# A change to a kernel

A Trainium2 kernel in raw Bass. Each change is traced through the code before it is run; then its result is given, and at the end why.

## The inputs

The reference program's inputs, by name, type and shape:

~~~text
x: float32 [3125, 256]
src: int32 [103125]
dst: int32 [103125]
edge_attr_8: float32 [103125, 8]
edge_weight: float32 [103125]
L0_gnn_Wq: float32 [256, 256]
L0_gnn_Wk: float32 [256, 256]
L0_gnn_Wv: float32 [256, 256]
L0_gnn_Wo: float32 [256, 256]
L0_ffn_router_w1: float32 [256, 128]
L0_ffn_router_b1: float32 [128]
L0_ffn_router_w2: float32 [128, 6]
L0_ffn_router_b2: float32 [6]
L0_ffn_expert_w1: float32 [6, 256, 256]
L0_ffn_expert_b1: float32 [6, 256]
L0_ffn_expert_w2: float32 [6, 256, 256]
L0_ffn_expert_b2: float32 [6, 256]
L0_ffn_expert_w3: float32 [6, 256, 256]
L0_ffn_expert_b3: float32 [6, 256]
L1_gnn_weight: float32 [256, 256]
L1_gnn_attn_l: float32 [4, 64]
L1_gnn_attn_r: float32 [4, 64]
L1_ffn_Wr: float32 [256, 8]
L1_ffn_br: float32 [8]
L1_ffn_W1: float32 [8, 256, 256]
L1_ffn_b1: float32 [8, 256]
L1_ffn_g1: float32 [8, 256]
L1_ffn_be1: float32 [8, 256]
L1_ffn_m1: float32 [8, 256]
L1_ffn_v1: float32 [8, 256]
L1_ffn_W2: float32 [8, 256, 256]
L1_ffn_b2: float32 [8, 256]
L1_ffn_g2: float32 [8, 256]
L1_ffn_be2: float32 [8, 256]
L1_ffn_m2: float32 [8, 256]
L1_ffn_v2: float32 [8, 256]
L1_ffn_Wo: float32 [8, 256, 256]
L1_ffn_bo: float32 [8, 256]
L2_gnn_W: float32 [2, 128, 256]
L2_gnn_b: float32 [2, 128]
L2_gnn_a: float32 [2, 256]
L2_ffn_weight: float32 [256, 256]
L2_ffn_bias: float32 [256]
L3_gnn_W: float32 [256, 256]
L3_gnn_b: float32 [256]
L3_ffn_gamma: float32 [256]
L3_ffn_beta: float32 [256]
L3_ffn_Wr: float32 [256, 8]
L3_ffn_br: float32 [8]
L3_ffn_W1: float32 [8, 256, 512]
L3_ffn_b1: float32 [8, 512]
L3_ffn_W2: float32 [8, 512, 256]
L3_ffn_b2: float32 [8, 256]
~~~

## The kernel

This version passes the check below. Parts that the changes do not touch are left out, as marked.

~~~python
import concourse.bass as bass
from concourse import mybir
from contextlib import ExitStack
fp32 = mybir.dt.float32
i32 = mybir.dt.int32
bf16 = mybir.dt.bfloat16
ALU = mybir.AluOpType
ACT = mybir.ActivationFunctionType
AX = mybir.AxisListType
P = 128
N = 3125
F = 256
E = 103125
TILES = -(-N // P)
NP = TILES * P
GROUP = 5
GROUPS = TILES // GROUP
# ... lines 18 to 22 left out
    def sb(self, name, shape, dt=fp32):
        return self.ctx.enter_context(self.nc.sbuf_tensor(f"{self.name}_{name}", shape, dt))
    def ps(self, name, shape, dt=fp32):
        return self.ctx.enter_context(self.nc.psum_tensor(f"{self.name}_{name}", shape, dt))
    def sem(self, name):
        self.sems.append(self.nc.alloc_semaphore(f"{self.name}_{name}"))
        return self.sems[-1]
# ... lines 30 to 36 left out
def rows_at(ap):
    return bass.IndirectOffsetOnAxis(ap=ap, axis=0)
def projection_phase(nc, name, ident_dram, a_dram, w_drams, out_drams, res_dram=None, bias_dram=None,
# ... lines 40 to 42 left out
    cuts = [(n, min(n + 512, row)) for n in range(0, row, 512)]
    own_res = res_dram is not None and res_dram is not a_dram
    with ExitStack() as ctx:
        s = Scope(nc, ctx, name)
        ident = s.sb("ident", [P, P])
        w = s.sb("w", [P, 2, row])
        bias = s.sb("bias", [P, row]) if bias_dram is not None else None
# ... lines 50 to 56 left out
        epsb = s.sb("epsb", [P, 1])
# ... lines 58 to 84 left out
        add_more, vector_group = beside(s) if beside else (None, None)
# ... lines 86 to 88 left out
        with nc.Block() as block:
# ... lines 90 to 204 left out
            def _(dve):
# ... lines 206 to 242 left out
                def take(g, t):
# ... lines 244 to 248 left out
                    if bias is None and res is not None and res_dram is not None:
                        dve.tensor_tensor(to, src, res[:, at, :], ALU.add).then_inc(tile_out, 1)
                    elif bias is None:
                        dve.tensor_copy(to, src).then_inc(tile_out, 1)
# ... lines 253 to 256 left out
                    else:
                        dve.tensor_tensor(to, src, bias[:], ALU.add).then_inc(tile_out, 1)
# ... lines 259 to 269 left out
                for g in range(GROUPS):
# ... lines 271 to 279 left out
                    if vector_group:
# ... lines 281 to 287 stand in the diff
    KC = 2 if deep else MB
    halves = [(0, 3), (3, GROUP)]
    routed = len(router) == 4
    with ExitStack() as ctx:
        s = Scope(nc, ctx, name)
        ident = s.sb("ident", [P, P])
# ... lines 294 to 308 left out
        bn = [[s.sb(f"bn{i}{j}", [P, Ex, m]) for j in range(4)] if len(act) == 6 else None
              for i, (m, act) in enumerate(zip(sizes, hidden_act))]
# ... lines 311 to 313 left out
        epsb = s.sb("epsb", [P, 2])
# ... lines 315 to 319 left out
        mixed = s.sb("mixed", [P, GROUP, F])
        mean = s.sb("mean", [P, GROUP, F // MIX])
# ... lines 322 to 332 left out
        before = s.sb("before", [P, Ex, Ex])
# ... lines 334 to 350 left out
        features_loaded = s.sem("features_loaded")
        weights_loaded = s.sem("weights_loaded")
        pool_set = s.sem("pool_set")
        bn_ready = s.sem("bn_ready")
        bn_std = s.sem("bn_std")
# ... lines 356 to 378 left out
        expert_out = s.sem("expert_out")
# ... lines 380 to 385 stand in the diff
        norms = 2 if inner_norm else 1
        exps = 2 if gate == "softmax_top2_softmax" else 1
        n_bn = sum(b is not None for b in bn)
# ... lines 389 to 406 left out
        feature_loads = [(to[:], of) for to, of in by_feature]
        with nc.Block() as block:
            @block.sync
            def _(sp):
# ... lines 411 to 413 left out
                for to, of in feature_loads:
                    sp.dma_start(to, of, allow_slow_non_contiguous=True).then_inc(features_loaded, 16)
# ... lines 416 to 437 left out
            def _(pool):
                pool.memset(epsb[:, 0:1], EPS)
                pool.memset(epsb[:, 1:2], 1e-3)
                pool.iota(steps[:], [[-1, Ex], [1, Ex]], base=0, channel_multiplier=0)
                pool.drain().then_inc(pool_set, 1)
# ... lines 443 to 462 stand in the diff
                    act.wait_ge(turned, g + 2)
# ... lines 464 to 470 left out
                    if routed:
                        for i, (t0, t1) in enumerate(halves):
                            act.wait_ge(router_hidden, 2 * g + i + 1)
                            act.activation(rh[:, t0 * P:t1 * P], pA[:, i, 0:(t1 - t0) * P], ACT.Relu,
                                           bias=rb1[:, 0:1]).then_inc(router_act, 1)
                for i in range(exps):
# ... lines 477 to 482 stand in the diff
                        for layer, m_n in enumerate(sizes):
                            to = (h1, h2)[layer]
                            for t0, t1 in halves:
# ... lines 486 to 493 left out
            def _(pe):
# ... lines 495 to 521 left out
                with pe.Fori(0, GROUPS) as g:
                    pe.wait_ge(hidden_ready, HID * g + 1)
                    j = 0
                    for e in range(Ex):
# ... lines 526 to 553 left out
                        for b, (t0, t1) in enumerate(banks):
                            pe.wait_ge(hidden_ready, HID * g + (done[len(sizes) - 1, 0 if t1 <= 3 else 1] + 1))
# ... lines 556 to 566 left out
            def _(dve):
                def by_tile(v):
                    return v.rearrange("p (t a) -> p t a", a=1).to_broadcast([P, TILES, MIX])
# ... lines 570 to 573 left out
                dve.tensor_reduce(mix_top[:], score[:], AX.X, ALU.max)
                dve.drain()
                dve.tensor_tensor(score[:], score[:], by_tile(mix_top[:]), ALU.subtract).then_inc(mix_shifted, 1)
# ... lines 577 to 583 stand in the diff
                        if b is not None:
                            g_, be_, m_, sd_ = b
# ... lines 586 to 588 left out
                            dve.tensor_tensor(hb[i][:], hb[i][:], m_[:], ALU.subtract)
                            dve.drain()
                            dve.tensor_tensor(hb[i][:], hb[i][:], hs[i][:], ALU.mult)
# ... lines 592 to 599 stand in the diff
                dve.reciprocal(mix_top[:], mix_top[:])
                dve.drain()
                dve.tensor_tensor(alpha[:], alpha[:], by_tile(mix_top[:]), ALU.mult)
                dve.drain()
                def mix(g):
                    tiles = slice(g * GROUP, (g + 1) * GROUP)
                    dve.tensor_tensor(mixed[:].rearrange("p t (h d) -> p t h d", h=MIX),
                                      right[:, tiles, 0:F].rearrange("p t (h d) -> p t h d", h=MIX),
# ... lines 608 to 614 stand in the diff
                    dve.tensor_tensor(xh, xh, mean[:].rearrange("p t (a d) -> p t a d", a=1)
                                      .to_broadcast([P, GROUP, MIX, F // MIX]), ALU.add)
# ... lines 617 to 622 stand in the diff
                        for t in range(GROUP):
                            dve.bn_stats(stats[:, t, :], of[:, t, :])
# ... lines 625 to 649 left out
                for i in range(exps):
# ... lines 651 to 667 left out
                    dve.tensor_tensor(z2[:], z[:], wide(top), ALU.subtract).then_inc(shifted, 1)
# ... lines 669 to 702 left out
REGION = NP + PAIR
SLABS = 3
# ... lines 705 to 711 stand in the diff
    KC = 2 if deep else MB
# ... lines 713 to 719 stand in the diff
    exps = 2 if gate == "softmax_top2_softmax" else 1
    with ExitStack() as ctx:
        s = Scope(nc, ctx, name)
        ident = s.sb("ident", [P, P])
# ... lines 724 to 727 left out
        if slab:
            hw, slabs, x, weight_slabs, slab_bias = slab
# ... lines 730 to 748 left out
        epsb = s.sb("epsb", [P, 1])
# ... lines 750 to 792 left out
        xs = s.sb("xs", [P, 2, ROW])
# ... lines 794 to 808 left out
        part = s.sb("part", [P, 2, 1])
# ... lines 810 to 820 left out
        base_ready = s.sem("base_ready")
# ... lines 822 to 827 stand in the diff
        var_ready = s.sem("var_ready")
# ... lines 829 to 854 left out
        pool_waited = s.sem("pool_waited")
# ... lines 856 to 877 left out
        def blocks_of(eng, run, loaded=None):
            for e in range(Ex):
                if loaded:
                    eng.wait_ge(loaded[e], 16)
                    eng.sem_inc(weights_used, 1)
# ... lines 883 to 895 left out
        with nc.Block() as block:
            @block.sync
            def _(sp):
                def store_base(g):
                    sp.dma_start(rows(out_dram, g, GROUP * P), x[:, tiles_of(g), :]).then_inc(base_stored, 16)
                def load_slab(j):
                    if j >= SLABS:
                        sp.wait_ge(slab_summed, j - SLABS + 1)
                    sp.dma_start(slabs[:, j % SLABS, :], weight_slabs[j, :, :]).then_inc(slab_loaded[j % SLABS], 16)
# ... lines 905 to 925 left out
                for e in range(Ex):
                    sp.dma_start(wc[:, e], w3[e].rearrange("(k p) n -> p k n", p=P)).then_inc(late_loaded[e], 16)
# ... lines 928 to 930 left out
                else:
# ... lines 932 to 937 stand in the diff
                sp.wait_ge(scattered, 16 * 2 * TILES)
# ... lines 939 to 945 left out
                sp.wait_ge(all_added, 1)
# ... lines 947 to 956 stand in the diff
                pool.iota(nodes[:], [[-P, TILES]], base=NP - 1, channel_multiplier=-1)
                pool.iota(beyond[:], [[0, 1]], base=1, channel_multiplier=1, allow_small_or_imprecise_dtypes=True)
                pool.drain().then_inc(pool_set, 1)
                pool.sem_inc(xs_turned, 1)
                pool.sem_inc(plain_ready, 1)
                pool.sem_inc(xs_read, 1)
                pool.dma_start(primed[:], ident_dram[0:1, :]).then_inc(ys_stored, 16)
                def wait_apart(sem, value):
                    pool.wait_ge(sem, value)
                    pool.sem_inc(pool_waited, 1)
                for g in range(PARTS):
                    wait_apart(place_ready, g + 1)
                    for t in range(*parts[g]):
                        for c in range(2):
                            pool.indirect_dma_start(out=sorted_dram, in_=xn[:, t, :], in_offset=None,
                                                    out_offset=rows_at(place_i[:, c, t:t + 1])).then_inc(scattered, 16)
                wait_apart(plan_ready, 1)
                wait_apart(base_stored, 16 * GROUPS)
                with pool.Fori(0, block_total(pool) + 1) as j:
                    wait_apart(ys_ready, j + 1)
                    for c in range(2):
                        pool.indirect_dma_start(out=out_dram, in_=ys[:, c, :], in_offset=None,
                                                out_offset=rows_at(target[:, c:c + 1]), compute_op=ALU.add,
# ... lines 980 to 983 left out
                pool.sem_inc(all_added, 1)
            @block.scalar
            def _(act):
                act.wait_ge(pool_set, 1)
# ... lines 988 to 992 left out
                for step in range(PARTS + 1):
                    if step < PARTS:
                        n = size(step)
# ... lines 996 to 1002 stand in the diff
                        if step > 0:
                            act.wait_ge(logits_ready, step)
# ... lines 1005 to 1007 left out
                        if routed:
                            for i, (t0, t1) in enumerate(halves(step)):
# ... lines 1010 to 1016 stand in the diff
                act.wait_ge(plan_ready, 1)
                def run(e, b):
                    for j in range(HID):
                        act.wait_ge(hidden_product, b * HID + (j + 1))
                        if j < MB:
                            to, bias = h1[:, j, :], ha[:, e, j:j + 1]
                        else:
                            to, bias = h2[:, j - MB, :], hb[:, e, j - MB:j - MB + 1]
                        act.activation(to, pA[j][:, 0:PAIR], act_1, bias=bias).then_inc(hidden_ready, 1)
                blocks_of(act, run)
            @block.tensor
            def _(pe):
                if not slab:
                    pe.wait_ge(const_loaded, 16 * len(consts))
                pe.wait_ge(pool_set, 1)
# ... lines 1032 to 1040 left out
                def route_group(g):
                    pe.wait_ge(xT_ready, g + 1)
                    if routed:
                        for i, (t0, t1) in enumerate(halves(g)):
                            for k in range(2):
                                last = nc.tensor.matmul(pA[i][:, 0:(t1 - t0) * P], rw1[:, k, :],
                                                        all_xT[:, k, t0 * P:t1 * P], start=(k == 0), stop=(k == 1))
                            last.then_inc(router_hidden, 1)
                        pe.wait_ge(router_act, HALVES[g + 1])
                    if g > 1:
                        pe.wait_ge(logits_read, g - 1)
                    for t in range(size(g)):
                        logits = pA[2 + g % 2][:, t * Ex:(t + 1) * Ex]
                        if routed:
                            last = nc.tensor.matmul(logits, rh[:, t * P:(t + 1) * P], rw2[:], start=True, stop=True)
                        else:
                            for k in range(2):
                                last = nc.tensor.matmul(logits, all_xT[:, k, t * P:(t + 1) * P], rw[:, k, :],
                                                        start=(k == 0), stop=(k == 1))
                    last.then_inc(logits_ready, 1)
                def count_group(g):
                    pe.wait_ge(best_ready, g + 1)
                    if g > 0:
                        pe.wait_ge(place_ready, g)
                    pairs = both[:, 0:size(g), :].rearrange("p t e -> p (t e)")
# ... lines 1066 to 1072 stand in the diff
                        pe.wait_ge(value_ready, j - 1)
# ... lines 1074 to 1083 stand in the diff
                            if j == t1 + 1:
                                turn_group(g)
                            elif j == t1 + 2:
                                route_group(g)
                            elif j == t1 + 3:
# ... lines 1089 to 1095 stand in the diff
                    count_group(PARTS - 1)
                    pe.wait_ge(value_ready, TILES)
# ... lines 1098 to 1110 left out
                def run(e, b):
                    pe.wait_ge(xs_ready, b + 1)
                    for m in range(MB):
                        for k in range(2):
                            last = nc.tensor.matmul(pA[m][:, 0:PAIR], wa[:, e, k, m * P:(m + 1) * P], xT[:, k, :],
                                                    start=(k == 0), stop=(k == 1))
                        last.then_inc(hidden_product, 1)
                    pe.wait_ge(xs_loaded, b * 16 + 32)
                    turn()
                    if deep:
                        pe.wait_ge(hidden_ready, b * HID + MB)
                        for m in range(2):
                            for k in range(2):
                                last = nc.tensor.matmul(pA[MB + m][:, 0:PAIR], wb[:, e, k, m * P:(m + 1) * P], h1[:, k, :],
                                                        start=(k == 0), stop=(k == 1))
                            last.then_inc(hidden_product, 1)
                    pe.wait_ge(hidden_ready, b * HID + HID)
                    pe.wait_ge(plain_ready, b * 2 + 1)
                    for a in range(2):
                        for k in range(KC):
                            last = nc.tensor.matmul(pX[:, (a + 1) * 512:(a + 1) * 512 + F], last_h[:, k, a * P:(a + 1) * P],
                                                    wc[:, e, k, :], start=(k == 0), stop=(k == KC - 1))
                        last.then_inc(out_product, 1)
# ... lines 1134 to 1139 left out
            def _(dve):
                def norm(g):
                    at, n = parts[g][0], size(g)
                    if not slab:
                        dve.wait_ge(x_loaded[at // GROUP], 16)
                    for i in range(norms):
                        of = x if i == 0 else xn
                        for t in range(n):
                            dve.bn_stats(stats[:, t, :], of[:, at + t, 0:F])
                        dve.drain()
                        for t in range(n):
                            last = dve.bn_aggr(mv[:, t, :], stats[:, t, :])
                        last.then_inc(var_ready, 1)
                        dve.wait_ge(std_ready, norms * g + i + 1)
                        dve.reciprocal(rstd[:, 0:n], std[:, 0:n])
                        dve.drain()
                        for t in range(n):
                            last = dve.tensor_scalar(xn[:, at + t, 0:F], of[:, at + t, 0:F], mv[:, t, 0:1],
                                                     rstd[:, t:t + 1], ALU.subtract, ALU.mult)
                        if i == 1:
                            dve.drain()
                            every = [P, n, F]
                            mine = xn[:, of_part(g), 0:F]
                            dve.tensor_tensor(mine, mine, gamma[:].rearrange("p (a n) -> p a n", a=1).to_broadcast(every), ALU.mult)
                            dve.drain()
                            last = dve.tensor_tensor(mine, mine, beta[:].rearrange("p (a n) -> p a n", a=1).to_broadcast(every),
                                                     ALU.add)
                        last.then_inc(xn_ready, 1)
                        dve.drain()
                def choose(g):
# ... lines 1170 to 1176 left out
                    dve.tensor_tensor(z, pA[2 + g % 2][:, 0:n * Ex].rearrange("p (t e) -> p t e", e=Ex),
                                      rb[:].rearrange("p (a e) -> p a e", a=1).to_broadcast(wide), ALU.add).then_inc(logits_read, 1)
# ... lines 1179 to 1225 left out
                def put(g):
                    mine, n = of_part(g), size(g)
                    spot = spot_all[:, 0:n]
                    dve.wait_ge(prefix_ready, g + 1)
                    for t in range(n):
                        dve.tensor_tensor(offset[:, t + 1, :], offset[:, t, :], pS[:, 256 + t * Ex:256 + (t + 1) * Ex], ALU.add)
                        dve.drain()
                    dve.tensor_tensor(spot, offset[:, 0:n, :], pS[:, 0:n * Ex].rearrange("p (t e) -> p t e", e=Ex),
                                      ALU.add)
                    dve.drain()
                    dve.tensor_copy(offset[:, 0, :], offset[:, n, :])
                    if g == PARTS - 1:
                        dve.drain()
                        dve.tensor_tensor(number[:], offset[:, 0, :], regionf[:], ALU.subtract)
                        dve.drain()
                        dve.tensor_copy(rows_of[:], number[:])
                        dve.drain().then_inc(rows_counted, 1)
                    for c in range(2):
                        dve.tensor_tensor(picked[:, c, mine, :], best[:, c, mine, :], spot, ALU.mult)
                    dve.drain()
                    dve.tensor_reduce(place[:, :, mine], picked[:, :, mine, :], AX.X, ALU.add)
                    dve.drain()
                    dve.tensor_copy(place_i[:, :, mine], place[:, :, mine])
                    dve.drain().then_inc(place_ready, 1)
# ... lines 1250 to 1287 left out
                dve.wait_ge(pool_set, 1)
# ... lines 1289 to 1299 left out
                if slab:
                    dve.wait_ge(slab_bias_loaded, 16)
                    for j in range(TILES):
                        take_slab(j)
# ... lines 1304 to 1317 stand in the diff
                    for step in range(PARTS + 2):
                        if step < PARTS:
                            norm(step)
# ... lines 1321 to 1325 left out
                def copy_turned(b):
                    dve.wait_ge(xs_turned, b + 2)
                    dve.tensor_copy(xT[:].rearrange("p k n -> p (k n)"), pX[:, 0:2 * PAIR]).then_inc(xs_ready, 1)
                    dve.tensor_copy(side[:], xs[:, :, F:ROW]).then_inc(xs_read, 1)
# ... lines 1330 to 1347 left out
                def run(e, b):
                    share_out(b)
                    weigh(e)
                    copy_turned(b + 1)
                    for a in range(2):
                        dve.wait_ge(out_product, b * 2 + (a + 1))
                        dve.tensor_tensor(plain[:, a, :], pX[:, (a + 1) * 512:(a + 1) * 512 + F], bc[:, e, :], ALU.add)\
                            .then_inc(plain_ready, 1)
                    dve.drain()
                dve.memset(plain[:], 0.0)
                dve.memset(part[:], 0.0)
                dve.tensor_scalar(aimed[:], beyond[:, 0:1].to_broadcast([P, 2]), float(NP - 1), None, ALU.add)
                dve.drain()
                dve.wait_ge(weights_loaded, 16 * len(weights))
# ... lines 1362 to 1378 stand in the diff
                     "top2_softmax", a[p + "W1"], ACT.Gelu, a[p + "b1"], None, None, a[p + "W2"], a[p + "b2"],
                     inner_norm=(a[p + "gamma"], a[p + "beta"]), slab=slab)
R = 8
SETS = 4
LAG = 2
SLOTS = 64
MAIN = SLOTS // R
ALL_TILES = TILES + 3
N_EXTRA, EXTRA_BASE = 0, 1
NODE, START, DEGREE, TARGET = 0, 1, 2, 3
EDGE_ROWS = -(-E // P)
BUCKETS = P
HEADS = 8
HD = F // HEADS
MSG = HEADS * (HD + 1)
STATE = MSG + HEADS
EDGE = 1 + HEADS
# ... lines 1396 to 1398 left out
def find_edges(nc, s, perm, edges_dram, edges):
    slot = s.sb("edge_slot", [P, SLOTS])
    degree = s.sb("edge_degree", [P, TILES])
    pen = s.sb("edge_pen", [P, GROUP, SLOTS])
    slot_set = s.sem("edge_slot_set")
    edges_loaded = [s.sem(f"edges_loaded{g}") for g in range(GROUPS)]
    def gather(pool):
        pool.iota(slot[:], [[1, SLOTS]], base=0, channel_multiplier=0, allow_small_or_imprecise_dtypes=True)\
            .then_inc(slot_set, 1)
        for k in range(TILES):
            pool.indirect_dma_start(out=edges[:, k].rearrange("p s c -> p (s c)"), out_offset=None, in_=edges_dram,
                                    in_offset=rows_at(perm[:, k, START:START + 1])).then_inc(edges_loaded[k // GROUP], 16)
    def compute(dve, g):
        if g == 0:
            dve.tensor_copy(degree[:], perm[:, 0:TILES, DEGREE])
            dve.wait_ge(slot_set, 1)
# ... lines 1415 to 1422 left out
        bias = edges[:].bitcast(fp32)[:, mine, :, 1:EDGE]
# ... lines 1424 to 1431 left out
        before = s.sb("before", [P, P])
# ... lines 1433 to 1452 left out
        run = s.sb("run", [P, BUCKETS, TILES])
# ... lines 1454 to 1460 left out
        spare = s.sb("spare", [P, 3, 4], i32)
# ... lines 1462 to 1466 left out
        ident = s.sb("ident", [P, P])
# ... lines 1468 to 1473 left out
        epsb = s.sb("epsb", [P, 1])
# ... lines 1475 to 1483 left out
        pool_set = s.sem("pool_set")
# ... lines 1485 to 1776 left out
        weight = [s.sb(f"weight{k}", [P, R, HEADS]) for k in range(SETS)]
# ... lines 1778 to 1782 left out
        ident = s.sb("ident", [P, P])
# ... lines 1784 to 1805 left out
        pool_waited = s.sem("pool_waited")
# ... lines 1807 to 1814 left out
        bias = edges[:].bitcast(fp32).rearrange("p t s c -> p (t s) c")
        source = edges[:].rearrange("p t s c -> p (t s) c")
# ... lines 1817 to 1998 left out
        weight = s.sb("weight", [P, 2, HEADS])
# ... lines 2000 to 2009 left out
        pool_waited = s.sem("pool_waited")
# ... lines 2011 to 2104 left out
def own_rows(nc, s, loaded, state_dram, place, natural):
# ... lines 2106 to 2108 left out
    def gather(pool):
        for k in range(TILES):
            pool.indirect_dma_start(out=raw[:, k, :], out_offset=None, in_=state_dram[0:NP, :],
                                    in_offset=rows_at(place[:, k:k + 1])).then_inc(loaded[k // GROUP], 16)
# ... lines 2113 to 2123 left out
                          inv[:].rearrange("p t (h a) -> p t h a", a=1).to_broadcast([P, GROUP, HEADS, HD]), ALU.mult)
        dve.drain().then_inc(ready, 1)
# ... lines 2126 to 2146 stand in the diff
    def compute(dve, g):
        if g == 0:
            dve.tensor_copy(degf[:], natural[:, :, 1])
            dve.memset(low[:, TILES:SLOT_TILES, :], NOWHERE)
            dve.memset(high[:, TILES:SLOT_TILES, :], 0.0)
            dve.memset(weight[:, TILES:SLOT_TILES, :], 0.0)
            dve.drain()
            dve.wait_ge(slot_set, 1)
            dve.tensor_tensor(valid[:], slot[:].rearrange("p (a s) -> p a s", a=1).to_broadcast([P, TILES, SLOTS]),
                              degf[:].rearrange("p (t a) -> p t a", a=1).to_broadcast([P, TILES, SLOTS]), ALU.is_lt)
        if g == GROUPS - 2:
            dve.wait_ge(link_loaded, 16 * TILES)
            dve.tensor_scalar(part[:], link[:, :, :, 0], P - 1, None, ALU.bitwise_and)
            dve.drain()
            dve.tensor_copy(low[:, real, :], part[:])
            dve.drain()
            dve.tensor_scalar(part[:], link[:, :, :, 0], 7, None, ALU.logical_shift_right)
            dve.scalar_tensor_tensor(low[:, real, :], low[:, real, :], -NOWHERE, valid[:], ALU.add, ALU.mult)
            dve.drain()
            dve.tensor_copy(high[:, real, :], part[:])
# ... lines 2167 to 2177 stand in the diff
    TURNS = -(-BOTH // CHUNK)
    with ExitStack() as ctx:
        s = Scope(nc, ctx, name)
        ident = s.sb("ident", [P, P])
        ident16 = s.sb("ident16", [P, P], bf16)
        iota = s.sb("iota", [P, P])
# ... lines 2184 to 2201 left out
        pool_set = s.sem("pool_set")
# ... lines 2203 to 2209 left out
        row_turned = s.sem("row_turned")
# ... lines 2211 to 2216 stand in the diff
                    run(two * 2 + v, v)
            if PAIRS % 2:
                run(PAIRS - 1, 0)
        with nc.Block() as block:
            @block.sync
            def _(sp):
                sp.dma_start(ident[:], a["ident"]).then_inc(const_loaded, 16)
# ... lines 2224 to 2234 left out
                sp.wait_ge(slab_stored, 16 * PAIRS + 32)
                sp.wait_ge(row_stored, 16 * PAIRS + 16)
            @block.gpsimd
            def _(pool):
                pool.iota(iota[:], [[1, P]], base=0, channel_multiplier=0, allow_small_or_imprecise_dtypes=True)
                pool.drain().then_inc(pool_set, 1)
                pool.sem_inc(pairs_summed, AHEAD)
                pool.sem_inc(row_read, 1)
                pool.sem_inc(row_stored, 16)
                pool.sem_inc(slab_stored, 32)
                pool.wait_ge(at_loaded, 32)
                for k in range(TILES):
# ... lines 2247 to 2252 stand in the diff
                dve.wait_ge(const_loaded, 16)
                dve.wait_ge(pool_set, 1)
# ... lines 2255 to 2262 left out
                def pick(i):
                    dve.tensor_copy(picked[:], slots[:, :, bass.ds(i * 2, 2), :]).then_inc(slots_picked, 1)
# ... lines 2265 to 2313 left out
            def _(act):
# ... lines 2315 to 2329 left out
                act.sem_inc(pairs_read, 2)
# ... lines 2331 to 2337 left out
        part = s.sb("part", [P, 1], i32)
# ... lines 2339 to 2343 left out
        source = s.sb("source", [P, 1], i32)
        weight = s.sb("weight", [P, 1])
# ... lines 2346 to 2354 left out
        pool_waited = s.sem("pool_waited")
        def rows_at(ap):
            return bass.IndirectOffsetOnAxis(ap=ap, axis=0)
# ... lines 2358 to 2431 left out
def edge_phase(nc, name, h, number, cells_of, x_dram, out_dram):
    HEADS = 2
    HD = F // HEADS
# ... lines 2435 to 2602 left out
def build_program(nc, a, out):
    def dram(name, shape, dt=fp32):
        return nc.dram_tensor(name, shape, dt, kind="Internal").ap()
    ident = a["ident"]
# ... lines 2607 to 2609 left out
    xs = [a["x"]] + [dram(f"x{i}", (NP, F)) for i in range(1, 6)]
    xt = dram("xt", (NP, F + 8))
    by_expert = dram("by_expert", (8 * REGION, ROW))
    count_table = dram("count_table", (TABLE_TILES * P * NP, 1))
    weight_table = dram("weight_table", (TABLE_TILES * P * NP, 1))
    count_rows = count_table.rearrange("(r c) a -> r (c a)", c=NP)
    weight_slabs = weight_table.rearrange("(t p n) a -> t p (n a)", p=P, n=NP)
    with nc.sbuf_tensor("perm", [P, ALL_TILES, 4], i32) as perm, \
            nc.sbuf_tensor("counts", [1, ALL_TILES * 2], i32) as counts, \
            nc.sbuf_tensor("main_bodies", [P, TILES], fp32) as main_bodies, \
            nc.sbuf_tensor("place", [P, TILES], i32) as place, \
            nc.sbuf_tensor("natural", [P, TILES, 2], i32) as natural:
        with nc.sbuf_tensor("edges", [P, TILES, SLOTS, EDGE], i32) as edges:
            front_phase(nc, "front", a, a["dst_ends"], a["dst_key"], order, perm, counts, natural, place, main_bodies, edges,
                        kv, q)
            attention_phase(nc, "gnn0", a, perm, main_bodies, edges, kv, q, state)
# ... lines 2626 to 2641 stand in the diff
            edge_phase(nc, "gnn2", h, number, count_rows, xs[4], xs[5])
    with nc.sbuf_tensor("x6", [P, TILES, F], fp32) as x6, nc.sbuf_tensor("hw", [P, TILES, F], fp32) as hw, \
            nc.sbuf_tensor("slabs", [P, SLABS, TILES * P], fp32) as slabs:
# ... lines 2645 to 2649 left out
def lay_out(inputs):
# ... lines 2651 to 2654 left out
    spare = E + 2 * P
# ... lines 2656 to 2691 left out
~~~

## The check

Each version is built for the chip and then run in the instruction-level simulator with its race detector on. The run must end, and the outputs must be finite and agree with the reference within bounds. A version can fail by a data race, a semaphore race, a deadlock, NaN or inf, wrong values, a read of memory that it has not written, or a refusal by the build. The simulator fills memory that was never written with NaN and refuses most reads of bytes that still belong to an earlier tile.

## Change 1, to the kernel above

~~~diff
--- before.py
+++ after.py
@@ -281,7 +281,7 @@
                         vector_group(dve, g)
 MIX = 4
 def moe_phase(nc, name, ident_dram, left, right, x_dram, mixed_dram, out_dram, router, gate, w1, hidden_act, w2, w3, b3,
-              inner_norm=None):
+              beside, inner_norm=None):
     Ex, _, H = w1.shape
     MB = H // P
     deep = w2 is not None
@@ -380,6 +380,7 @@
         combined = s.sem("combined")
         stored = s.sem("stored")
         HID = Ex * 2 * (MB + 2 * deep)
+        add_more = beside(s)
         banks = [(0, 2), (2, 4), (4, 5)]
         BANKS = len(banks)
         OUT = Ex * BANKS
@@ -443,20 +444,19 @@
                 for sem in (logits_ready, xT_ready, turned, hidden_ready, combined):
                     pool.sem_inc(sem, 1)
                 pool.sem_inc(stored, 16)
+                add_more(pool)
             @block.scalar
             def _(act):
                 act.wait_ge(mix_shifted, 1)
                 act.activation(alpha[:], score[:], ACT.Exp).then_inc(mix_ready, 1)
                 act.wait_ge(pool_set, 1)
                 act.wait_ge(const_loaded, 16 * len(loads))
-                if n_bn:
-                    act.wait_ge(features_loaded, 16 * len(feature_loads))
-                for b in bn:
-                    if b is not None:
-                        act.activation(b[3][:], b[3][:], ACT.Sqrt, bias=epsb[:, 1:2]).then_inc(bn_std, 1)
-                if n_bn:
-                    act.wait_ge(bn_ready, 1)
                 for g in range(GROUPS):
+                    if n_bn and g == GROUPS - 3:
+                        act.wait_ge(features_loaded, 16 * len(feature_loads))
+                        for b in bn:
+                            if b is not None:
+                                act.activation(b[3][:], b[3][:], ACT.Sqrt, bias=epsb[:, 1:2]).then_inc(bn_std, 1)
                     for i in range(norms):
                         act.wait_ge(var_ready, norms * g + i + 1)
                         act.activation(std[:], mv[:, :, 1], ACT.Sqrt, bias=epsb[:, 0:1]).then_inc(std_ready, 1)
@@ -477,6 +477,8 @@
                     act.wait_ge(shifted, i + 1)
                     act.activation(ex[:], z2[:], ACT.Exp).then_inc(exp_ready, 1)
                 act.wait_ge(features_loaded, 16 * len(feature_loads))
+                if n_bn:
+                    act.wait_ge(bn_ready, 1)
                 with act.Fori(0, GROUPS) as g:
                     j = 0
                     for e in range(Ex):
@@ -577,7 +579,10 @@
                 dve.wait_ge(const_loaded, 16 * len(loads))
                 dve.wait_ge(pool_set, 1)
                 dve.tensor_scalar(before[:], steps[:], 0.0, None, ALU.is_lt)
-                if n_bn:
+                dve.drain()
+                def fold_features():
+                    if not n_bn:
+                        return
                     dve.wait_ge(features_loaded, 16 * len(feature_loads))
                     dve.wait_ge(bn_std, n_bn)
                     for i, b in enumerate(bn):
@@ -592,8 +597,6 @@
                             dve.drain()
                             dve.tensor_tensor(hb[i][:], hb[i][:], be_[:], ALU.add)
                     dve.drain().then_inc(bn_ready, 1)
-                else:
-                    dve.drain()
                 dve.wait_ge(mix_ready, 1)
                 dve.tensor_reduce(mix_top[:], alpha[:], AX.X, ALU.add)
                 dve.drain()
@@ -608,7 +611,9 @@
                                       alpha[:, tiles, :].rearrange("p t (h a) -> p t h a", a=1).to_broadcast([P, GROUP, MIX, F // MIX]),
                                       ALU.mult)
                     dve.drain()
-                    dve.tensor_reduce(mean[:], mixed[:].rearrange("p t (h d) -> p t d h", h=MIX), AX.X, ALU.add)
+                    dve.tensor_tensor(mixed[:, :, 0:F // 2], mixed[:, :, 0:F // 2], mixed[:, :, F // 2:F], ALU.add)
+                    dve.drain()
+                    dve.tensor_tensor(mean[:], mixed[:, :, 0:F // 4], mixed[:, :, F // 4:F // 2], ALU.add)
                     dve.drain()
                     dve.wait_ge(row_loaded[g], 16)
                     xh = x2[g % 2][:].rearrange("p t (h d) -> p t h d", h=MIX)
@@ -617,6 +622,8 @@
                     dve.drain().then_inc(x_mixed, 1)
                 for g in range(GROUPS):
                     mix(g)
+                    if g == GROUPS - 2:
+                        fold_features()
                     dve.wait_ge(turned, g + 1)
                     for i in range(norms):
                         of = x2[g % 2] if i == 0 else xn
@@ -705,7 +712,7 @@
 ROW = F + 4
 TARGET_ROW, CHOICE, AHEAD, SHARE = F, F + 1, F + 2, F + 3
 def sparse_moe_phase(nc, name, ident_dram, before_dram, x_dram, out_dram, sorted_dram, router, gate, w1, act_1, b1,
-                     w2, b2, w3, b3, inner_norm=None, slab=None):
+                     w2, b2, w3, b3, inner_norm=None, slab=None, clear=None):
     Ex, _, H = w1.shape
     MB = H // P
     deep = w2 is not None
@@ -713,7 +720,7 @@
     HID = MB + 2 * deep
     BLOCKS = TILES + Ex
     routed = len(router) == 4
-    cuts = [0, 5, 10, 15, 20, 23, 25] if slab else [0, 2, 5, 10, 15, 20, 25]
+    cuts = [0, 5, 10, 15, 20, 23, 25] if slab else [0, 5, 10, 15, 20, 25]
     parts = list(zip(cuts, cuts[1:]))
     PARTS = len(parts)
     norms = 2 if inner_norm else 1
@@ -822,6 +829,7 @@
         value_ready = s.sem("value_ready")
         zero_set = s.sem("zero_set")
         base_stored = s.sem("base_stored")
+        cells_cleared = s.sem("cells_cleared")
         all_added = s.sem("all_added")
         xs_read = s.sem("xs_read")
         pool_set = s.sem("pool_set")
@@ -932,6 +940,13 @@
                     for g in range(GROUPS):
                         sp.wait_ge(x_loaded[g], 16)
                         store_base(g)
+                if clear:
+                    sp.wait_ge(pool_set, 1)
+                    for late_rows in clear[1]:
+                        sp.dma_start(late_rows.rearrange("(p n m) a -> p n (m a)", p=P, m=clear[0].shape[1]),
+                                     clear[0][:].rearrange("p (a m) -> p a m", a=1)
+                                     .to_broadcast([P, LATE * NP // clear[0].shape[1], clear[0].shape[1]]))\
+                            .then_inc(cells_cleared, 16)
                 clear_rows(sp, range(0, Ex, 2))
                 sp.wait_ge(plan_ready, 1)
                 sp.wait_ge(cleared, 16 * Ex)
@@ -947,10 +962,14 @@
                 sp.wait_ge(weights_loaded, 16 * len(weights))
                 for e in range(Ex):
                     sp.wait_ge(late_loaded[e], 16)
+                if clear:
+                    sp.wait_ge(cells_cleared, 16 * len(clear[1]))
             @block.gpsimd
             def _(pool):
                 pool.memset(epsb[:], EPS)
                 pool.memset(ones[:], 1.0)
+                if clear:
+                    pool.memset(clear[0][:], 0.0)
                 pool.iota(steps[:], [[-1, Ex], [1, Ex]], base=0, channel_multiplier=0)
                 pool.iota(region[:], [[REGION, Ex]], base=0, channel_multiplier=0)
                 pool.iota(count[:], [[1, BLOCKS + 1]], base=0, channel_multiplier=0)
@@ -996,7 +1015,7 @@
                         for i in range(norms):
                             act.wait_ge(var_ready, norms * step + i + 1)
                             act.activation(std[:, 0:n], mv[:, 0:n, 1], ACT.Sqrt, bias=epsb[:, 0:1]).then_inc(std_ready, 1)
-                    if step > 0 and not slab:
+                    if step > 0 and (not slab or step == PARTS - 2):
                         exponentials(step - 1)
                     if step < PARTS:
                         act.wait_ge(turned, step + 1)
@@ -1010,7 +1029,7 @@
                                 act.wait_ge(router_hidden, HALVES[step] + i + 1)
                                 act.activation(rh[:, t0 * P:t1 * P], pA[i][:, 0:(t1 - t0) * P], ACT.Relu,
                                                bias=rb1[:, 0:1]).then_inc(router_act, 1)
-                        if slab:
+                        if slab and step != PARTS - 3:
                             exponentials(step)
                 clear_rows(act, range(1, Ex, 2))
                 act.wait_ge(weights_loaded, 16 * len(weights))
@@ -1066,7 +1085,7 @@
                     nc.tensor.matmul(pS[:, 0:size(g) * Ex], earlier[:], pairs, start=True, stop=True)
                     nc.tensor.matmul(pS[:, 256:256 + size(g) * Ex], ones[:], pairs, start=True, stop=True)\
                         .then_inc(prefix_ready, 1)
-                def sum_slab(j):
+                def sum_slab(j, between=None):
                     if j >= SLABS:
                         pe.wait_ge(slab_loaded[j % SLABS], 16 * (j // SLABS))
                     if j >= 2:
@@ -1074,10 +1093,12 @@
                     for b in range(TILES):
                         last = nc.tensor.matmul(pA[j % 2][:, 0:F], slabs[:, j % SLABS, b * P:(b + 1) * P], hw[:, b, :],
                                                 start=(b == 0), stop=(b == TILES - 1))
+                        if between and b == 4:
+                            between()
                     last.then_inc(slab_summed, 1)
                 if slab:
                     for j in range(TILES):
-                        sum_slab(j)
+                        sum_slab(j, (lambda: route_group(PARTS - 2)) if j == TILES - 1 else None)
                         if j == 2:
                             pe.wait_ge(const_loaded, 16 * len(consts))
                         for g, (_, t1) in enumerate(parts[:-2]):
@@ -1089,7 +1110,6 @@
                                 count_group(g)
                         if j == TILES - 2:
                             turn_group(PARTS - 2)
-                            route_group(PARTS - 2)
                     count_group(PARTS - 2)
                     turn_group(PARTS - 1)
                     route_group(PARTS - 1)
@@ -1304,14 +1324,17 @@
                         for g, (_, t1) in enumerate(parts):
                             if j == t1 - 1 and g < PARTS - 1:
                                 norm(g)
-                            if g < PARTS - 2 and j == t1 + 1:
+                            if g < PARTS - 3 and j == t1 + 1:
                                 choose(g)
-                            if g < PARTS - 2 and j == t1 + 2:
+                            if g < PARTS - 3 and j == t1 + 2:
                                 put(g)
-                        if j == TILES - 2:
+                        if j == TILES - 3:
+                            choose(PARTS - 3)
+                            put(PARTS - 3)
+                        elif j == TILES - 2:
                             choose(PARTS - 2)
+                    norm(PARTS - 1)
                     put(PARTS - 2)
-                    norm(PARTS - 1)
                     choose(PARTS - 1)
                     put(PARTS - 1)
                 else:
@@ -1362,17 +1385,17 @@
                 copy_turned(0)
                 blocks_of(dve, run)
                 share_out(block_total(dve))
-def ffn0(nc, a, x, out, by_expert):
+def ffn0(nc, a, x, out, by_expert, clear):
     p = "L0_ffn_"
     sparse_moe_phase(nc, "ffn0", a["ident"], a["before"], x, out, by_expert[0:6 * REGION, :],
                      (a[p + "router_w1"], a[p + "router_b1"], a[p + "router_w2"], a[p + "router_b2"]),
                      "softmax_top2_softmax", a[p + "expert_w1"], ACT.Relu, a[p + "expert_b1"],
-                     a[p + "expert_w2"], a[p + "expert_b2"], a[p + "expert_w3"], a[p + "expert_b3"])
-def ffn1(nc, a, left, right, x, mixed, out):
+                     a[p + "expert_w2"], a[p + "expert_b2"], a[p + "expert_w3"], a[p + "expert_b3"], clear=clear)
+def ffn1(nc, a, left, right, x, mixed, out, beside):
     p = "L1_ffn_"
     moe_phase(nc, "ffn1", a["ident"], left, right, x, mixed, out, (a[p + "Wr"], a[p + "br"]), "softmax", a[p + "W1"],
               [(ACT.Relu, *(a[p + n + str(i)] for n in ("b", "g", "be", "m", "v"))) for i in (1, 2)],
-              a[p + "W2"], a[p + "Wo"], a[p + "bo"])
+              a[p + "W2"], a[p + "Wo"], a[p + "bo"], beside)
 def ffn3(nc, a, x, slab, out, by_expert):
     p = "L3_ffn_"
     sparse_moe_phase(nc, "ffn3", a["ident"], a["before"], x, out, by_expert, (a[p + "Wr"], a[p + "br"]),
@@ -2126,21 +2149,37 @@
     return gather, normalize
 CAP = 3e38
 TABLE_TILES = TILES + 1
+DENSE = 22
+LATE = TILES - DENSE
+BESIDE_TABLES = [(i, j) for i in range(13) for j in range(2)]
+BESIDE_DENSE = [(i, j) for i in range(13, SLOTS) for j in range(2)]
 SLOT_TILES = TABLE_TILES + 2
 NOWHERE = 999.0
-def find_slots(nc, s, natural, links_dram, slots):
+def find_slots(nc, s, natural, links_dram, slots, cell_at, cell_of):
     low, high, weight = slots[:, 0], slots[:, 1], slots[:, 2]
     slot = s.sb("slot", [P, SLOTS])
     degf = s.sb("degf", [P, TILES])
     link = s.sb("link", [P, TILES, SLOTS, 2], i32)
     part = s.sb("part", [P, TILES, SLOTS], i32)
     valid = s.sb("valid", [P, TILES, SLOTS])
+    late = slice(DENSE, TILES)
+    spare = s.sb("spare", [P, SLOTS])
+    node_i = s.sb("node_i", [P, LATE], i32)
+    tile_i = s.sb("tile_i", [P, LATE], i32)
+    row_base = s.sb("row_base", [P, LATE])
+    slab_base = s.sb("slab_base", [P, LATE])
+    source = s.sb("source", [P, LATE, SLOTS])
+    source_i = s.sb("source_i", [P, LATE, SLOTS], i32)
+    column = s.sb("column", [P, LATE, SLOTS])
     slot_set = s.sem("slot_set")
     link_loaded = s.sem("link_loaded")
     real = slice(0, TILES)
     def gather(pool):
-        pool.iota(slot[:], [[1, SLOTS]], base=0, channel_multiplier=0, allow_small_or_imprecise_dtypes=True)\
-            .then_inc(slot_set, 1)
+        pool.iota(spare[:], [[-1, SLOTS]], base=NP - 1, channel_multiplier=0, allow_small_or_imprecise_dtypes=True)
+        pool.iota(node_i[:], [[P, LATE]], base=DENSE * P, channel_multiplier=1)
+        pool.iota(tile_i[:], [[1, LATE]], base=DENSE, channel_multiplier=0)
+        pool.iota(slot[:], [[1, SLOTS]], base=0, channel_multiplier=0, allow_small_or_imprecise_dtypes=True)
+        pool.drain().then_inc(slot_set, 1)
         for k in range(TILES):
             pool.indirect_dma_start(out=link[:, k].rearrange("p s c -> p (s c)"), out_offset=None, in_=links_dram,
                                     in_offset=rows_at(natural[:, k, 0:1])).then_inc(link_loaded, 16)
@@ -2167,11 +2206,61 @@
             dve.tensor_scalar(low[:, real, :], low[:, real, :], NOWHERE, None, ALU.add)
             dve.tensor_copy(weight[:, real, :], link[:].bitcast(fp32)[:, :, :, 1])
             dve.drain()
+            find_cells(dve)
+    def find_cells(dve):
+        wide = [P, LATE, SLOTS]
+        spares = spare[:].rearrange("p (a s) -> p a s", a=1).to_broadcast(wide)
+        def by_tile(v):
+            return v[:].rearrange("p (t a) -> p t a", a=1).to_broadcast(wide)
+        dve.tensor_copy(source[:], link[:, late, :, 0])
+        dve.tensor_scalar(row_base[:], node_i[:], float(NP), None, ALU.mult)
+        dve.scalar_tensor_tensor(slab_base[:], tile_i[:], float(P * NP - P), node_i[:], ALU.mult, ALU.add)
+        dve.drain()
+        dve.tensor_tensor(source[:], source[:], spares, ALU.subtract)
+        dve.drain()
+        dve.tensor_tensor(source[:], source[:], valid[:, late, :], ALU.mult)
+        dve.drain()
+        dve.tensor_tensor(source[:], source[:], spares, ALU.add)
+        dve.drain()
+        dve.tensor_copy(source_i[:], source[:])
+        dve.tensor_tensor(cell_at[:, 0], source[:], by_tile(row_base), ALU.add)
+        dve.drain()
+        dve.tensor_scalar(part[:, late, :], source_i[:], 7, None, ALU.logical_shift_right)
+        dve.drain()
+        dve.tensor_copy(column[:], part[:, late, :])
+        dve.drain()
+        dve.scalar_tensor_tensor(source[:], column[:], float(-P), source[:], ALU.mult, ALU.add)
+        dve.scalar_tensor_tensor(column[:], column[:], float(P), by_tile(slab_base), ALU.mult, ALU.add)
+        dve.drain()
+        dve.scalar_tensor_tensor(cell_at[:, 1], source[:], float(NP), column[:], ALU.mult, ALU.add)
+        dve.tensor_copy(cell_of[:, 0], valid[:, late, :])
+        dve.tensor_tensor(cell_of[:, 1], weight[:, late, :], valid[:, late, :], ALU.mult)
+        dve.drain()
     return gather, compute
-def table_phase(nc, name, a, slots, count_rows, weight_slabs, xt_dram, left, right_rows):
+def add_cells(s, tables, cell_at, cell_of, rounds):
+    added = [[s.sem(f"cells_added{j}_{t}") for t in range(LATE)] for j in range(2)]
+    pool_waited = s.sem("cells_waited")
+    def run(pool):
+        issued = [0, 0]
+        for i, j in rounds:
+            for t in range(LATE):
+                if issued[j] > 0:
+                    pool.wait_ge(added[j][t], issued[j] * 16)
+                    pool.sem_inc(pool_waited, 1)
+                pool.indirect_dma_start(out=tables[j], in_=cell_of[:, j, t, i:i + 1], in_offset=None,
+                                        out_offset=rows_at(cell_at[:, j, t, i:i + 1]), compute_op=ALU.add)\
+                    .then_inc(added[j][t], 16)
+            issued[j] += 1
+        for j in range(2):
+            for t in range(LATE):
+                if issued[j] > 0:
+                    pool.wait_ge(added[j][t], issued[j] * 16)
+                    pool.sem_inc(pool_waited, 1)
+    return run
+def table_phase(nc, name, a, slots, count_rows, weight_slabs, xt_dram, left, right_rows, beside):
     CHUNK = 8
     CHUNKS = P // CHUNK
-    PAIRS = TABLE_TILES // 2
+    PAIRS = DENSE // 2
     BOTH = 2 * TILES
     HALF = CHUNK // 2
     AHEAD = 4
@@ -2211,6 +2300,7 @@
         row_read = s.sem("row_read")
         row_stored = s.sem("row_stored")
         slab_stored = s.sem("slab_stored")
+        add_more = beside(s)
         def all_pairs(eng, run):
             with eng.Fori(0, PAIRS // 2) as two:
                 for v in range(2):
@@ -2247,6 +2337,7 @@
                     for to, at in ((left, left_at), (right_rows, right_at)):
                         pool.indirect_dma_start(out=to[:, k, :], out_offset=None, in_=xt_dram,
                                                 in_offset=rows_at(at[:, k:k + 1])).then_inc(neighbours_loaded, 16)
+                add_more(pool)
                 pool.wait_ge(neighbours_loaded, 32 * TILES)
             @block.vector
             def _(dve):
@@ -2626,16 +2717,23 @@
         overflow_phase(nc, "over", perm, counts, a["edges"], kv, q, state)
         projection_phase(nc, "wo", ident, None, [a["L0_gnn_Wo"]], [xs[1]], res_dram=xs[0],
                          normalize=lambda s, loaded: own_rows(nc, s, loaded, state, place, natural))
-        ffn0(nc, a, xs[1], xs[2], by_expert)
-        with nc.sbuf_tensor("left", [P, TILES, F + 8], fp32) as left, \
-                nc.sbuf_tensor("right", [P, TILES, F + 8], fp32) as right:
-            with nc.sbuf_tensor("slots", [P, 3, SLOT_TILES, SLOTS], fp32) as slots:
-                projection_phase(nc, "xt", ident, xs[2], [a["L1_gnn_weight"]], [xt],
-                                 dots=((a["L1_gnn_attn_l"], 4), (a["L1_gnn_attn_r"], 4)),
-                                 beside=lambda s: find_slots(nc, s, natural, a["links"], slots))
-                table_phase(nc, "tables", a, slots, count_rows, weight_slabs, xt, left, right)
-            spill_phase(nc, "spill", perm, counts, a["src"], a["edge_weight"], count_table, weight_table)
-            ffn1(nc, a, left, right, xs[2], xs[3], xs[4])
+        tables = (count_table, weight_table)
+        late_rows = [t[DENSE * P * NP:TILES * P * NP, :] for t in tables]
+        with nc.sbuf_tensor("cell_at", [P, 2, LATE, SLOTS], i32) as cell_at, \
+                nc.sbuf_tensor("cell_of", [P, 2, LATE, SLOTS], fp32) as cell_of:
+            with nc.sbuf_tensor("zeros", [P, 640], fp32) as zeros:
+                ffn0(nc, a, xs[1], xs[2], by_expert, (zeros, late_rows))
+            with nc.sbuf_tensor("left", [P, TILES, F + 8], fp32) as left, \
+                    nc.sbuf_tensor("right", [P, TILES, F + 8], fp32) as right:
+                with nc.sbuf_tensor("slots", [P, 3, SLOT_TILES, SLOTS], fp32) as slots:
+                    projection_phase(nc, "xt", ident, xs[2], [a["L1_gnn_weight"]], [xt],
+                                     dots=((a["L1_gnn_attn_l"], 4), (a["L1_gnn_attn_r"], 4)),
+                                     beside=lambda s: find_slots(nc, s, natural, a["links"], slots, cell_at, cell_of))
+                    table_phase(nc, "tables", a, slots, count_rows, weight_slabs, xt, left, right,
+                                beside=lambda s: add_cells(s, tables, cell_at, cell_of, BESIDE_TABLES))
+                spill_phase(nc, "spill", perm, counts, a["src"], a["edge_weight"], count_table, weight_table)
+                ffn1(nc, a, left, right, xs[2], xs[3], xs[4],
+                     beside=lambda s: add_cells(s, tables, cell_at, cell_of, BESIDE_DENSE))
         with nc.sbuf_tensor("h", [P, TILES, F + 4], fp32) as h, nc.sbuf_tensor("number", [P, 2, NP], fp32) as number:
             projection_phase(nc, "h", ident, xs[4], [a["L2_gnn_W"]], [], bias_dram=a["L2_gnn_b"],
                              dots=((a["L2_gnn_a_src"], 2), (a["L2_gnn_a_dst"], 2)), rows_to=h, numbers=number)
~~~

### Trace

1. The hunks in order.
- `moe_phase` gains `beside`, and `add_more(pool)` runs last on its Pool queue.
- ACT's BN square roots move to `g == GROUPS - 3`, and its `bn_ready` wait moves before the hidden loop.
- DVE's BN fold becomes `fold_features()` after `mix(GROUPS - 2)`.
- `mean` comes from two adds over `mixed`.
- `sparse_moe_phase` gets `clear`, new `cuts` without a slab, and `cells_cleared`.
- With a slab, `exponentials`, `route_group`, `choose`, `put` and `norm` change order.
- `find_slots` fills `cell_at` and `cell_of`; `add_cells` accumulates them into tiles 22..24 of both tables.
- `table_phase` has PAIRS 11 instead of 13, and `build_program` allocates the new tensors.

2. BN move. GROUPS is 5. ACT increments `bn_std` twice at g=2. DVE waits `bn_std` >= 2 after mix(3). ACT reaches its g=2 code from the `var_ready` and `turned` counts of groups 0 and 1, and none of these needs `bn_ready`. ACT then needs var_ready for g=2, which DVE gives before it reaches the fold. `bn_ready` is waited for before `act.Fori(0, GROUPS)`, whose activations take `hb`. The ACT square root still has `pool_set` before it for `epsb[:, 1:2]`, and the `features_loaded` wait moved with it. The removed `else: dve.drain()` is replaced by the unconditional `dve.drain()` after `before`. No cycle.

3. Mean. F=256 and MIX=4, so heads lie at 0, 64, 128 and 192. The first add gives h0+h2 in 0:64 and h1+h3 in 64:128; after a drain, `mixed[:, :, 0:64] + mixed[:, :, 64:128]` is the sum of all four, of shape [P, 5, 64], which is `mean`. The in-place add reads and writes identical addresses. The Trainium skill, page "VectorE: DVE Perf Modes", gives `tensor_tensor` no 2-port mode, so no half runs ahead. Correct.

4. Does the new `cuts` break ffn0? Parts are now five of size 5. `x_loaded[at // GROUP]` becomes indices 0..4, each covering its whole part. Logit width 5*6=30 and the prefix offset 256 fit a bank as before. The loops use PARTS and `HALVES`; the definition of HALVES is left out. `exponentials(step - 1)` without a slab is unchanged in form. Closed on the printed lines.

5. Slab order, PARTS=6, parts (0,5) (5,10) (10,15) (15,20) (20,23) (23,25).
- ACT: steps 0..2 run exponentials(step). Step 3 skips. Step 4 does its std, then exponentials(3), then turned >= 5, later exponentials(4). Step 5 runs exponentials(5). Step 6 runs nothing. Each group runs once, ascending.
- DVE: choose(2) at j=16, put(2) at 17, norm(3) at 19, then at j=22 norm(4), choose(3), put(3). At j=23 choose(4). After the loop norm(5), put(4), choose(5), put(5).
- PE: turn(3) at 21, route(3) at 22, count(3) and turn(4) at 23, route(4) inside sum_slab(24), then count(4), turn(5), route(5) and the last count.

6. Can DVE's put(3) at j=22 block? It waits prefix_ready >= 4 from count(3), after sum_slab(23). That sum waits value_ready >= 22, and take_slab(22) has already passed. Its slab load waits slab_summed >= 21. Met. count(3) waits best_ready >= 4 (choose(3), already issued before put(3)) and place_ready >= 3 (put(2)). Choose(3) needs logits_ready >= 4 from route(3), after sum_slab(22), and exponentials(3), which ACT reaches once norm(4) gives var_ready. ACT needs nothing of put(3) there. No cycle.

7. Can sum_slab(24) block? It starts on value_ready >= 23, given at j=22. After b=4 it calls route_group(4), waiting xT_ready >= 5. ACT gives that at step 4 after exponentials(3) and turned >= 5, and turn(4) was issued at j=23 after norm(4). logits_read >= 3 holds. DVE's choose(4) stands at j=23, before take_slab(24), so from sum_slab(24) it needs only logits_ready 5, which comes mid-sum. The accumulation is in `pA[24 % 2]` = pA[0] and the logits in `pA[2]`. The route is the unrouted form for ffn3, so `pA[i]` is not used for router hidden values. The Trainium skill, page "PSUM — Partial Sum Buffer", says a `first_mm` clears bits only in its own bank and written quadrants. This leaves pA[0]'s partial sum alone if the `pA` entries occupy separate banks; their allocation is left out.

8. Tail. norm(5) needs ACT std at step 5, after exponentials(4), already fed by choose(4). PE count(4) has best_ready 5 and place_ready 4 (put(3)). turn(5) has xn_ready from norm(5). put(4) has prefix 5. choose(5) needs route(5), whose logits_read 4 is past; the last count needs best 6 and place 5, given by choose(5) and put(4). No cycle. `both` for group 4 is written by choose(4) only after put(3) has passed prefix 4, so count(3) has read it.

9. Clear. `late_rows` has 3*128*3200 = 1,228,800 elements; with p=128 and m=640, n=15, and `LATE * NP // 640` is also 15. `zeros` is set by the Pool memset before `pool.drain().then_inc(pool_set, 1)`, and SP waits for that. SP's end waits 16*2 on `cells_cleared`, so the zeros outlive both reads, and the rows are written before any add.

10. Cell arithmetic. Tables hold 26*128*3200 = 10,649,600 rows, below 2^24, so fp32 is exact. Count index: node*3200 + source. Slab index: slab_base = 409472t + 128t + p = 409600t + p, plus high*128, plus low*3200. PE reads `slabs[:, j, b*P:(b+1)*P]` with low on the partition, b = high and column = p. They match. Invalid slots take source 3199-s, in 3136..3199, with value 0: in bounds. Within one DMA each partition has its own p, hence its own row, so there is no repeated index.

11. Is `find_cells` ordered? `spare`, `node_i` and `tile_i` precede `pool.drain().then_inc(slot_set, 1)`, waited for at g==0. Reads after writes have drains: source, source_i, part, column. One spot has none: the add to `source` reads `column` and the next instruction overwrites `column` in place. That is a write after a read on one engine. The VectorE page says the next op does not start until the pipe empties, while warning that this does not make a read after a write safe; here the earlier op has consumed its inputs. The second op does not read the new `source`. Little risk remains.

12. `add_cells`. Each (j, t) semaphore has one DMA in flight: before round n, wait 16n. The skill's DMA page asks exactly that between accumulates to the same bytes. Different t hit different tiles, different j different tensors. In ffn1 each j reaches 51 rounds, 816. The last loop waits for everything before the phase ends, and the spill phase lies between two drained batches. Rounds 0..12 and 13..63 cover all 64 slots.

13. Table phase against those adds: PAIRS = 11 stores tiles 0..21; adds touch 22..24. `PAIRS // 2` is 5 with `run(10, 0)` after, the same odd shape as 13. Final waits scale with PAIRS. Tile 25 is no longer written. Slab loads read j < 25; whether the spill phase adds into tile 25 is left out, so a read of unwritten DRAM there stays open.

14. Space: cell tensors add 3072 B and zeros 2560 B, and the find_slots scratch is a few KiB; the totals cannot be formed.

15. Weighing. No certain fault is found. The riskiest new access is the accumulation into late rows beside the dense stores, closed by the zeroing waited for through `cells_cleared`, by PAIRS = 11 and by the per-tile waits. Remaining doubts are tile 25, space and the one undrained overwrite. The forecast is a pass.

Verdict before the run: it passes the check (chance of passing: 77 in 100).

### Result

The version passed the check. It also gave the right result on a Trainium2 chip.

## Why change 1 passed

A near version deadlocked:

~~~text
DeadlockException: Deadlock detected!
simulate(): machine quiescent with 10 timeline(s) still parked — deadlock:
  Core 0: DVE waits for ACT, ACT waits for DVE.
  The program has branches, so an instruction said to be still to come may never run.
  Core 0: DVE is stuck at I-16645 (Reciprocal, kernel.py:1174): ffn3_std_ready (Sem130) is 8 and must be >= 9. ACT I-14357 (Activation, kernel.py:1017) would add 1, but comes 2 instructions after I-14355, where ACT is stuck; 3 more instructions would add to it.
[cut]
~~~

From that version to this one:

~~~diff
--- before.py
+++ after.py
@@ -1016,5 +1016,5 @@
                             act.wait_ge(var_ready, norms * step + i + 1)
                             act.activation(std[:, 0:n], mv[:, 0:n, 1], ACT.Sqrt, bias=epsb[:, 0:1]).then_inc(std_ready, 1)
-                    if step > 0 and not slab:
+                    if step > 0 and (not slab or step == PARTS - 2):
                         exponentials(step - 1)
                     if step < PARTS:
@@ -1030,5 +1030,5 @@
                                 act.activation(rh[:, t0 * P:t1 * P], pA[i][:, 0:(t1 - t0) * P], ACT.Relu,
                                                bias=rb1[:, 0:1]).then_inc(router_act, 1)
-                        if slab:
+                        if slab and step != PARTS - 3:
                             exponentials(step)
                 clear_rows(act, range(1, Ex, 2))
~~~

The riskiest point is the tail of the slab path in ffn3, where ACT and DVE feed each other. With PARTS = 6 and cuts ending 20, 23, 25, DVE at j = 22 runs `norm(g)` for group 4 first, then `choose(PARTS - 3)`, that is group 3. So ACT must produce the std of group 4 before the exponentials of group 3. The lines `if step > 0 and (not slab or step == PARTS - 2):` and `if slab and step != PARTS - 3:` give that order: step 3 skips its exponentials, and step 4 does its `ACT.Sqrt` and then calls `exponentials(step - 1)`.

The near version ran `exponentials(3)` at the end of step 3. Its message has DVE in a Reciprocal waiting for ffn3_std_ready >= 9 at value 8. In `norms * g + i + 1` with two norms, 9 is group 4, first norm. ACT is stuck two instructions before the Activation that would add it. The wait it is stuck on is not printed; likely it is on group 3's shifted logits, which `choose(3)` supplies only after norm(4). DVE waits for ACT and ACT for DVE. The rule comes from the code and the message: on two in-order queues, of two crossing waits at least one must be fed by something ahead of the other queue's own wait.

The trace in hindsight. The forecast was right. Steps 5 and 6 decided it: "Step 3 skips. Step 4 does its std, then exponentials(3)" matches DVE's norm(4), choose(3) at j = 22. Step 15 names the late rows as riskiest and does not return to this order.

Step 11 says the VectorE page holds that "the next op does not start until the pipe empties"; that page adds that a next op that is not held starts earlier, so the sentence alone does not close the overwrite of `column`. The other recounted numbers hold: 15, 10,649,600, 409600t + p, 816, 11 pairs.

Steps 4, 7, 8 and 13 lean on left-out lines: `HALVES`, the `pA` allocation, the body of `choose`, the spill phase. The passing build and run settle space and show no refused read of tile 25 in that run.

To carry over. When one engine's per-group steps are reordered against another's in a hand-synchronised pipeline, as with norm(4) placed before choose(3), write both in-order queues side by side for the last groups and check that the partner issues std(4) before exponentials(3).
